# A change to a kernel

A Trainium2 kernel in Tile for eight cores. Each change is traced through the code before it is run; then its result is given, and at the end why.

## The reference

~~~python
import numpy as np
import jax
import jax.numpy as jnp
def _softmax(x, axis=-1):
    return jax.nn.softmax(x, axis=axis)
def _gelu(x):
    return jax.nn.gelu(x, approximate=True)
def _silu(x):
    return jax.nn.silu(x)
def _sigmoid(x):
    return jax.nn.sigmoid(x)
def _layernorm(x, axis=-1, eps=1e-05):
    m = jnp.mean(x, axis=axis, keepdims=True)
    v = jnp.var(x, axis=axis, keepdims=True)
    return (x - m) / jnp.sqrt(v + eps)
def _scatter_add(tgt, idx, src, axis=0):
    return tgt.at[idx].add(src)
def _segment_sum(src, seg, n):
    return jax.ops.segment_sum(src, seg, n)
kernel_name = 'mk_seq_postln_d1_jaxref_r8_846206'
def setup_float32(seed: int=0):
    np.random.seed(seed)
    _w = jnp.asarray
    def _L0_attn_setup():
        import jax, jax.numpy as jnp
        import numpy as np
        D_MODEL = 256
        N_HEADS = 16
        D_HEAD = D_MODEL // N_HEADS
        B, S = (2, 256)
        EPS = 1e-05
        def _mhsa(X, ln_g, ln_b, Wq, bq, Wk, bk, Wv, bv, Wo, bo):
            n_ctx = X.shape[-2]
            mu = jnp.mean(X, axis=-1, keepdims=True)
            var = jnp.mean(jnp.square(X - mu), axis=-1, keepdims=True)
            Xn = (X - mu) * jax.lax.rsqrt(var + EPS) * ln_g + ln_b
            def split_heads(t):
                return t.reshape(t.shape[:-1] + (N_HEADS, D_HEAD)).swapaxes(-2, -3)
            Q = split_heads(Xn @ Wq + bq)
            K = split_heads(Xn @ Wk + bk)
            V = split_heads(Xn @ Wv + bv)
            scores = jnp.einsum('bhqd,bhkd->bhqk', Q, K) / jnp.sqrt(jnp.float32(D_HEAD))
            causal = jnp.tril(jnp.ones((n_ctx, n_ctx), dtype=bool))
            scores = jnp.where(causal, scores, jnp.float32(-jnp.inf))
            A = jax.nn.softmax(scores, axis=-1)
            AV = jnp.einsum('bhqk,bhkd->bhqd', A, V)
            AV = AV.swapaxes(-2, -3).reshape(X.shape[:-1] + (D_MODEL,))
            return AV @ Wo + bo
        key = jax.random.key(0)
        ks = jax.random.split(key, 10)
        sd = 1.0 / np.sqrt(D_MODEL)
        inp = {'X': jax.random.normal(ks[0], (B, S, D_MODEL), dtype=jnp.float32), 'ln_g': jnp.ones((D_MODEL,), jnp.float32), 'ln_b': jnp.zeros((D_MODEL,), jnp.float32), 'Wq': jax.random.uniform(ks[1], (D_MODEL, D_MODEL), jnp.float32, -sd, sd), 'bq': jax.random.uniform(ks[2], (D_MODEL,), jnp.float32, -sd, sd), 'Wk': jax.random.uniform(ks[3], (D_MODEL, D_MODEL), jnp.float32, -sd, sd), 'bk': jax.random.uniform(ks[4], (D_MODEL,), jnp.float32, -sd, sd), 'Wv': jax.random.uniform(ks[5], (D_MODEL, D_MODEL), jnp.float32, -sd, sd), 'bv': jax.random.uniform(ks[6], (D_MODEL,), jnp.float32, -sd, sd), 'Wo': jax.random.uniform(ks[7], (D_MODEL, D_MODEL), jnp.float32, -sd, sd), 'bo': jax.random.uniform(ks[8], (D_MODEL,), jnp.float32, -sd, sd)}
        return inp
    _L0_attn_in = _L0_attn_setup()
    def _L0_ffn_setup():
        import jax, jax.numpy as jnp
        import numpy as np
        B, S, D, K, R = (4, 256, 256, 8, 64)
        key = jax.random.key(0)
        ks = jax.random.split(key, 7)
        x = jax.random.normal(ks[0], (B, S, D), dtype=jnp.float32)
        U = jax.random.normal(ks[1], (K, D, R), dtype=jnp.float32) * 0.02
        V = jax.random.normal(ks[2], (K, R, D), dtype=jnp.float32) * 0.02
        W1 = jax.random.normal(ks[3], (D, D), dtype=jnp.float32) * 0.02
        b1 = jnp.zeros((D,), dtype=jnp.float32)
        W2 = jax.random.normal(ks[4], (D, K), dtype=jnp.float32) * 0.02
        b2 = jnp.zeros((K,), dtype=jnp.float32)
        return {'x': x, 'U': U, 'V': V, 'W1': W1, 'b1': b1, 'W2': W2, 'b2': b2}
    _L0_ffn_in = _L0_ffn_setup()
    _d = {'L0_attn_X': _L0_attn_in['X'], 'L0_attn_ln_g': _L0_attn_in['ln_g'], 'L0_attn_ln_b': _L0_attn_in['ln_b'], 'L0_attn_Wq': _L0_attn_in['Wq'], 'L0_attn_bq': _L0_attn_in['bq'], 'L0_attn_Wk': _L0_attn_in['Wk'], 'L0_attn_bk': _L0_attn_in['bk'], 'L0_attn_Wv': _L0_attn_in['Wv'], 'L0_attn_bv': _L0_attn_in['bv'], 'L0_attn_Wo': _L0_attn_in['Wo'], 'L0_attn_bo': _L0_attn_in['bo'], 'L0_ffn_U': _L0_ffn_in['U'], 'L0_ffn_V': _L0_ffn_in['V'], 'L0_ffn_W1': _L0_ffn_in['W1'], 'L0_ffn_b1': _L0_ffn_in['b1'], 'L0_ffn_W2': _L0_ffn_in['W2'], 'L0_ffn_b2': _L0_ffn_in['b2']}
    _x0 = _d['L0_attn_X']
    _d['L0_attn_X'] = jax.random.normal(jax.random.fold_in(jax.random.key(0), 1), (2, 1024, 256), dtype=_x0.dtype)
    del _x0
    return _d
def reference_float32(L0_attn_X, L0_attn_ln_g, L0_attn_ln_b, L0_attn_Wq, L0_attn_bq, L0_attn_Wk, L0_attn_bk, L0_attn_Wv, L0_attn_bv, L0_attn_Wo, L0_attn_bo, L0_ffn_U, L0_ffn_V, L0_ffn_W1, L0_ffn_b1, L0_ffn_W2, L0_ffn_b2):
    def _L0_attn_ref(X, ln_g, ln_b, Wq, bq, Wk, bk, Wv, bv, Wo, bo):
        import jax, jax.numpy as jnp
        import numpy as np
        D_MODEL = 256
        N_HEADS = 16
        D_HEAD = D_MODEL // N_HEADS
        B, S = (2, 256)
        EPS = 1e-05
        def _mhsa(X, ln_g, ln_b, Wq, bq, Wk, bk, Wv, bv, Wo, bo):
            n_ctx = X.shape[-2]
            mu = jnp.mean(X, axis=-1, keepdims=True)
            var = jnp.mean(jnp.square(X - mu), axis=-1, keepdims=True)
            Xn = (X - mu) * jax.lax.rsqrt(var + EPS) * ln_g + ln_b
            def split_heads(t):
                return t.reshape(t.shape[:-1] + (N_HEADS, D_HEAD)).swapaxes(-2, -3)
            Q = split_heads(Xn @ Wq + bq)
            K = split_heads(Xn @ Wk + bk)
            V = split_heads(Xn @ Wv + bv)
            scores = jnp.einsum('bhqd,bhkd->bhqk', Q, K) / jnp.sqrt(jnp.float32(D_HEAD))
            causal = jnp.tril(jnp.ones((n_ctx, n_ctx), dtype=bool))
            scores = jnp.where(causal, scores, jnp.float32(-jnp.inf))
            A = jax.nn.softmax(scores, axis=-1)
            AV = jnp.einsum('bhqk,bhkd->bhqd', A, V)
            AV = AV.swapaxes(-2, -3).reshape(X.shape[:-1] + (D_MODEL,))
            return AV @ Wo + bo
        return _mhsa(X, ln_g, ln_b, Wq, bq, Wk, bk, Wv, bv, Wo, bo)
    def _L0_ffn_ref(x, U, V, W1, b1, W2, b2):
        import jax, jax.numpy as jnp
        import numpy as np
        B, S, D, K, R = (4, 256, 256, 8, 64)
        h = jax.nn.relu(jnp.einsum('bsd,de->bse', x, W1) + b1)
        alpha = jax.nn.softmax(jnp.einsum('bse,ek->bsk', h, W2) + b2, axis=-1)
        vx = jnp.einsum('krd,bsd->bskr', V, x)
        uvx = jnp.einsum('kdr,bskr->bskd', U, vx)
        out = jnp.einsum('bsk,bskd->bsd', alpha, uvx)
        return out
    x = L0_attn_X
    x = _layernorm(x + _L0_attn_ref(x, L0_attn_ln_g, L0_attn_ln_b, L0_attn_Wq, L0_attn_bq, L0_attn_Wk, L0_attn_bk, L0_attn_Wv, L0_attn_bv, L0_attn_Wo, L0_attn_bo), axis=-1)
    x = _layernorm(x + _L0_ffn_ref(x, L0_ffn_U, L0_ffn_V, L0_ffn_W1, L0_ffn_b1, L0_ffn_W2, L0_ffn_b2), axis=-1)
    return x
_drawn_inputs = setup_float32
def setup_float32(seed=0):
    import zlib
    import numpy as np
    out = dict(_drawn_inputs(seed))
    spreads = {'L0_attn_ln_g': (1.0, 0.6),
     'L0_attn_ln_b': (0.0, 0.1),
     'L0_ffn_b1': (0.0, 0.8),
     'L0_ffn_b2': (0.0, 0.8)}
    factors = {'L0_attn_Wq': 4.252,
     'L0_attn_bq': 8.0,
     'L0_attn_Wk': 4.257,
     'L0_attn_bk': 64.0,
     'L0_ffn_U': 3.13,
     'L0_ffn_V': 3.131,
     'L0_ffn_W1': 8.0,
     'L0_ffn_W2': 8.0,
     'L0_attn_bv': 2.737}
    for name, (base, spread) in spreads.items():
        noise = np.random.default_rng([zlib.crc32(name.encode()), seed]).standard_normal(out[name].shape)
        drawn = base * np.exp(spread * noise) if base else spread * noise
        out[name] = jnp.asarray(drawn.astype(out[name].dtype))
    for name, factor in factors.items():
        out[name] = (out[name] * factor).astype(out[name].dtype)
    return out
def setup_inputs():
    return {k: jnp.asarray(v).astype(jnp.bfloat16) for k, v in setup_float32(0).items()}
def reference(**inputs):
    out = reference_float32(**{k: v.astype(jnp.float32) for k, v in inputs.items()})
    return jax.tree.map(lambda v: v.astype(jnp.bfloat16), out)
~~~

## The kernel

This version passes the check below. Parts that the changes do not touch are left out, as marked.

~~~python
import concourse.bass as bass
import concourse.tile as tile
from concourse import mybir
F32 = mybir.dt.float32
BF16 = mybir.dt.bfloat16
I32 = mybir.dt.int32
ALU = mybir.AluOpType
ACTF = mybir.ActivationFunctionType
AX = mybir.AxisListType
SHIFT = 33.0
FB_ENGINES = (mybir.EngineType.PE, mybir.EngineType.DVE, mybir.EngineType.Activation, mybir.EngineType.Pool, mybir.EngineType.SP)
NEG = -1.0e30
SUM_MIN, SUM_MAX = 1.0e-32, 1.0e36
ALL_OK = 0x45800000
def input_shard_spec():
    return {"L0_attn_X": ("core_a", None, None)}
def kernel(tc, ins, outs):
    nc = tc.nc
    X = ins["L0_attn_X"]
    out = outs[0]
    with tc.sbuf_pool(name="cst", bufs=1) as cst, tc.sbuf_pool(name="wk", bufs=2) as wk, \
            tc.sbuf_pool(name="pp", bufs=6) as pp, \
# ... lines 23 to 25 left out
        def T(shape, dt, name):
            return cst.tile(shape, dt, name=name)
        x2 = X[0, :, :]
        xT = [T([128, 2, 512], BF16, "xT%d" % n) for n in range(2)]
# ... lines 30 to 34 left out
        wo = T([128, 2, 256], BF16, "wo")
        w1 = T([128, 2, 256], BF16, "w1")
        w2 = T([128, 2, 8], BF16, "w2")
        u_sb = T([128, 2, 8, 64], BF16, "u_sb")
        uT = T([128, 4, 256], BF16, "uT")
        vT = T([128, 2, 512], BF16, "vT")
        g = T([128, 2], BF16, "g")
        b = T([128, 2], BF16, "b")
        bq = T([128, 2], BF16, "bq")
        bv = T([128, 2], BF16, "bv")
        b1 = T([128, 2], BF16, "b1")
        bo = T([1, 256], BF16, "bo")
        b2 = T([1, 8], BF16, "b2")
        def wap(n):
            return ins[n].rearrange("(t p) e -> p t e", p=128)
        def vap(n):
            return ins[n].rearrange("(t p) -> p t", p=128)
        def xr_load(n):
            nc.scalar.dma_start(out=xr[n][:], in_=x2[512 * n:512 * (n + 1), :].rearrange("(t p) d -> p t d", p=128))
        nc.gpsimd.dma_start(out=g[:], in_=vap("L0_attn_ln_g"))
        xr_load(0)
        nc.sync.dma_start(out=wkk[:], in_=wap("L0_attn_Wk"))
# ... lines 57 to 60 left out
        onesb = T([128, 128], BF16, "onesb")
        ident = T([128, 128], BF16, "ident")
        cen = T([128, 2, 128], BF16, "cen")
        negt = T([128, 132], BF16, "negt")
        Lw = T([128, 132], BF16, "Lw")
        L = T([128, 128], BF16, "L")
# ... lines 67 to 70 left out
        eps = T([128, 1], F32, "eps")
# ... lines 72 to 80 left out
        nc.gpsimd.affine_select(out=ident[:], in_=onesb[:], pattern=[[-1, 128]], compare_op=ALU.is_equal,
                                fill=0.0, base=0, channel_multiplier=1)
        nc.gpsimd.dma_start(out=b[:], in_=vap("L0_attn_ln_b"))
        nc.gpsimd.dma_start(out=bq[:], in_=vap("L0_attn_bq"))
        nc.gpsimd.tensor_scalar(out=cen[:, 0, :], in0=ident[:], scalar1=-1.0 / 256, scalar2=None, op0=ALU.add)
        nc.gpsimd.memset(negt[:], NEG)
        for r in range(4):
            nc.gpsimd.affine_select(out=Lw[32 * r:32 * r + 32, :], in_=negt[32 * r:32 * r + 32, :], pattern=[[1, 132]],
                                    compare_op=ALU.is_gt, fill=0.0, base=-3, channel_multiplier=-4)
        nc.gpsimd.memset(vp[:, 0:4, :, 16:32], 1.0)
        nc.gpsimd.dma_start(out=bv[:], in_=vap("L0_attn_bv"))
        nc.gpsimd.dma_start(out=b1[:], in_=vap("L0_ffn_b1"))
        nc.gpsimd.memset(vp[:, 4:8, :, 16:32], 1.0)
        nc.gpsimd.memset(W01[:], 1.0)
        nc.gpsimd.affine_select(out=W01[:], in_=W01[:], pattern=[[1, 132]], compare_op=ALU.is_ge, fill=0.0, base=0, channel_multiplier=-1)
        nc.gpsimd.dma_start(out=bo[:], in_=ins["L0_attn_bo"][:].unsqueeze(0))
        nc.gpsimd.dma_start(out=w2[:], in_=wap("L0_ffn_W2"))
        nc.gpsimd.dma_start(out=b2[:], in_=ins["L0_ffn_b2"][:].unsqueeze(0))
        Mw = T([128, 516], F32, "Mw")
        nc.gpsimd.memset(Mw[:], NEG)
        nc.gpsimd.affine_select(out=Mw[:], in_=Mw[:], pattern=[[1, 516]], compare_op=ALU.is_gt, fill=0.0, base=-3, channel_multiplier=-4)
        b1f = T([128, 2], F32, "b1f")
        nc.gpsimd.tensor_copy(out=b1f[:], in_=b1[:])
        xr_load(1)
        nc.sync.dma_start_transpose(out=xT[1][:], in_=x2[512:1024, :])
        nc.sync.dma_start(out=wo[:], in_=wap("L0_attn_Wo"))
        pid_sp = nc.sync.partition_id()
        c_sp = pid_sp % 4
        nc.sync.dma_start(
            out=xo[:],
            in_=x2.rearrange("(h p c) d -> p h c d", h=2, c=4)[:, :, bass.ds(c_sp, 1), :],
        )
        for t in range(2):
# ... lines 114 to 124 left out
        def stats_dve(ts):
            for t in ts:
                nc.vector.bn_stats(out=st[:, t, :], in_=xr[t // 4][:, t % 4, :])
        def aggr_dve(ts):
            for t in ts:
                nc.vector.bn_aggr(out=mv[:, t, :], in_=st[:, t, :])
        def stats_act(n):
            s = slice(4 * n, 4 * n + 4)
            nc.scalar.activation(out=lnv[:, s], in_=mv[:, s, 1], func=ACTF.Ln, bias=eps[:, 0:1])
            nc.scalar.activation(out=rk[:, s], in_=lnv[:, s], func=ACTF.Exp, scale=-0.5)
        def split(n):
            s = slice(4 * n, 4 * n + 4)
            nc.vector.tensor_copy(out=rhi[:, s], in_=rk[:, s])
            nc.vector.tensor_tensor(out=rlo[:, s], in0=rk[:, s], in1=rhi[:, s], op=ALU.subtract)
        def stile():
            return ps_s.tile([128, 2, 512], F32, name="s")
        def mtile(shape, dt=F32):
            return ps_m.tile(shape, dt, name="m")
        def atile():
            return ps_a.tile([128, 512], F32, name="acc")
# ... lines 145 to 151 left out
        cvb = T([128, 2], BF16, "cvb")
# ... lines 153 to 158 left out
        def kmm(n, T_, dst):
            for kt in range(2):
                nc.tensor.matmul(dst, lhsT=ck[:, kt, 128 * T_:128 * (T_ + 1)], rhs=xT[n][:, kt, :], start=kt == 0, stop=kt == 1)
# ... lines 162 to 180 left out
        def mine(rb):
            return rb[:].rearrange("p (i c) -> p c i", c=4)[:, bass.ds(c_dve, 1), :]
        def qevac(h, T_, q, act=False, mid=None):
            qt = wk.tile([128, 1, 128], F32, name="qt")
            nc.vector.tensor_tensor(out=qt[:], in0=q, in1=mine(rbs0) if h == 0 else rown1[:], op=ALU.mult)
            if mid:
                mid()
            for e in range(2):
                dst = qm[:, T_, e, 128 * h:128 * (h + 1)]
                if act and e == 1:
                    return lambda: nc.vector.tensor_scalar(out=qm[:, T_, 1, 128 * h:128 * (h + 1)], in0=qt[:, 0, :], scalar1=cqv[:, T_:T_ + 1],
                                                           scalar2=m_eo[:, 1:2], op0=ALU.add, op1=ALU.mult)
                if act:
                    nc.scalar.activation(out=dst, in_=qt[:, 0, :], func=ACTF.Identity, scale=m_eo[:, e:e + 1], bias=cqm[:, e:e + 1])
                else:
                    nc.vector.tensor_scalar(out=dst, in0=qt[:, 0, :], scalar1=cqv[:, T_:T_ + 1],
                                            scalar2=m_eo[:, e:e + 1], op0=ALU.add, op1=ALU.mult)
        def dummy(dst, n, width=512):
            for _ in range(n):
                nc.tensor.matmul(dst[:, 0:width], lhsT=onesb[:], rhs=onesb[:, 0:1].broadcast_to([128, width]), start=True, stop=True)
# ... lines 201 to 262 left out
        def f_m01():
            nc.vector.tensor_copy(out=M01[:].unsqueeze(2),
                                  in_=W01[:, bass.ds(c_dve, 128)].rearrange("p (x c) -> p x c", c=4)[:, :, 0:1])
        def f_mask(k):
            def f():
                for o, w in ((0, 128), (224, 64)):
                    blk = P_t[k][:, :, o:o + 2 * w].rearrange("p r (s x) -> p r s x", s=2)[:, :, :, 0:32]
                    nc.gpsimd.tensor_tensor(out=blk, in0=blk, in1=M01[:].unsqueeze(1).unsqueeze(1).broadcast_to([128, 4, 2, 32]), op=ALU.mult)
            return f
        kt1s = []
        def f_kt1():
            kt1s.append(mtile([128, 512]))
            kmm(0, 1, kt1s[0][:])
# ... lines 276 to 279 left out
        def f_vm(t):
            def f():
                if t % 2 == 0:
                    pv[t // 2] = mtile([128, 2, 256])
                vmm(t, pv[t // 2][:, t % 2, :])
            return f
        def f_ve(t):
            return lambda: vevac(t, pv[t // 2][:, t % 2, :], nc.vector)
        def f_st():
            stats_dve(range(5, 8))
            aggr_dve(range(4, 8))
        def f_act1():
            stats_act(1)
        def f_split():
            split(1)
# ... lines 295 to 301 left out
        def f_rb1():
# ... lines 303 to 305 left out
            nc.vector.tensor_copy(out=rown1[:], in_=mine(p))
            rb1p.append(p)
        def f_rbs1():
            nc.vector.tensor_copy(out=rbs1[:], in_=rb1p[0][:])
        def f_q1(T_):
            return lambda: qevac(1, T_, pq1[0][:, T_:T_ + 1, :])
        xob = T([128, 2, 256], BF16, "xob")
        def f_cbo():
            p = mtile([128, 512])
            for T_ in range(2):
                nc.tensor.matmul(p[:, 0:256], lhsT=cvb[:, T_:T_ + 1].broadcast_to([128, 128]), rhs=wo[:, T_, :], start=T_ == 0, stop=False)
            nc.tensor.matmul(p[:, 0:256], lhsT=onesb[0:1, :], rhs=bo[:], start=False, stop=True)
            nc.vector.tensor_tensor(out=xob[:], in0=xo[:, :, 0, :], in1=p[:, 0:256].unsqueeze(1).broadcast_to([128, 2, 256]), op=ALU.add)
        def f_k1(T_):
            def f():
                pk = mtile([128, 512])
                kmm(1, T_, pk[:])
                nc.vector.tensor_tensor(out=kT[:, T_, 512:1024], in0=pk[:], in1=rbs1[:], op=ALU.mult)
            return f
        def f_v1(tt):
            def f():
                pv = mtile([128, 2, 256])
                for j in range(2):
                    vmm(2 * tt + j, pv[:, j, :])
                for j in range(2):
                    vevac(2 * tt + j, pv[:, j, :], nc.vector)
            return f
        yo = [T([128, 256], BF16, "y0"), T([128, 256], BF16, "y1")]
        avs = [T([128, 2, 128], BF16, "av%d" % h) for h in range(2)]
# ... lines 335 to 338 left out
        for h, T_, e, c in order:
# ... lines 340 to 345 left out
        S_t, P_t, acc_t = {}, {}, {}
        PE_MASK = {10, 11}
        def dum(n, T_=0, h=0, width=256):
            def f():
                if (h, T_) not in acc_t:
                    acc_t[h, T_] = atile()
                for _ in range(n):
                    nc.tensor.matmul(acc_t[h, T_][:, 256:256 + width], lhsT=onesb[:], rhs=onesb[:, 0:1].broadcast_to([128, width]), start=True, stop=True)
            return f
        def emit_S(k, rp):
            h, T_, e, segs, width, first, last = pairs[k]
            if rp == 0:
                P_t[k] = pp.tile([128, 4, 512], BF16, name="P")
            S = stile()
# ... lines 360 to 374 left out
        def emit_PV(k):
# ... lines 376 to 379 left out
            P = P_t[k]
# ... lines 381 to 386 left out
        def fin_p(h, T_, part):
            def f():
                acc = acc_t[h, T_]
                rec = recs[h][:, T_, :, :]
                if part == 0:
                    fe[h, T_] = wk.tile([128, 288], F32, name="tt"), wk.tile([128, 4, 2, 16], BF16, name="avn")
                tt, avn = fe[h, T_]
                if part == 0:
                    nc.vector.transpose(out=tt[:, 0:256], in_=acc[:, 0:256])
                elif part == 1:
                    nc.vector.reciprocal(out=rec, in_=tt[:, 16:240].rearrange("p (e x) -> p e x", e=2)[:, :, 0:97:32])
                elif part == 2:
                    nc.vector.tensor_tensor(out=avn[:].rearrange("p b e d -> p e b d"),
                                            in0=tt[:].rearrange("p (e x) -> p e x", e=2)[:, :, 0:128].rearrange("p e (b x) -> p e b x", x=32)[:, :, :, 0:16],
                                            in1=rec.unsqueeze(3).broadcast_to([128, 2, 4, 16]), op=ALU.mult)
                else:
                    nc.vector.transpose(out=avs[h][:, T_, :], in_=avn[:].rearrange("p b e d -> p (b e d)"))
            return f
        def fin(h, T_):
            def f():
                for part in range(4):
                    fin_p(h, T_, part)()
            return f
        def ln_tiles(nm):
            return wk.tile([128, 2], F32, name=nm + "m"), wk.tile([128, 1], F32, name=nm + "r")
        def ln_a(mr, nm, bias):
            l = wk.tile([128, 1], F32, name=nm + "l")
            nc.scalar.activation(out=l[:], in_=mr[0][:, 1:2], func=ACTF.Ln, bias=bias)
            nc.scalar.activation(out=mr[1][:], in_=l[:], func=ACTF.Exp, scale=-0.5)
        def ln_b(src, mr, dst):
            nc.vector.tensor_scalar(out=dst, in0=src, scalar1=mr[0][:, 0:1], scalar2=mr[1][:, 0:1],
                                    op0=ALU.subtract, op1=ALU.mult)
        shares = {}
        def tail(h, redo=False, share=None):
            def pm(big=False):
                if h == 1 and big and not redo:
                    return stile()[:, 0, :]
                return mtile([128, 512])[:]
            pos_ = {}
            x1 = wk.tile([128, 256], BF16, name="x1")
            x1T = wk.tile([128, 2, 128], BF16, name="x1T")
            hT = wk.tile([128, 2, 128], BF16, name="hT")
            nm = wk.tile([128, 1], F32, name="nm")
            ex = wk.tile([128, 8], BF16, name="ex")
            es = wk.tile([128, 1], F32, name="es")
            vxs = wk.tile([128, 512], F32, name="vxs")
            ee = wk.tile([128, 1], F32, name="ee")
            x1e = wk.tile([128, 256], BF16, name="x1e")
            vx = wk.tile([128, 4, 128], BF16, name="vx")
            mr1 = ln_tiles("l1")
            s61 = wk.tile([128, 6], F32, name="l1s")
            s62 = wk.tile([128, 6], F32, name="l2s")
            mr2 = share[1] if share else ln_tiles("l2")
            def s0():
                po = pos_["o"] = pm(True)[:, 0:256]
                nc.tensor.matmul(po, lhsT=ident[:], rhs=xob[:, h, :], start=True, stop=False)
            def s1():
                po = pos_["o"]
                for T_ in range(2):
                    nc.tensor.matmul(po, lhsT=avs[h][:, T_, :], rhs=wo[:, T_, :], start=False, stop=T_ == 1)
                nc.vector.bn_stats(out=s61[:], in_=po)
            def s1g():
                nc.vector.bn_aggr(out=mr1[0][:], in_=s61[:])
            def s1a():
                ln_a(mr1, "l1", eps[:, 0:1])
            def s1b():
                ln_b(pos_["o"], mr1, x1[:])
            def s2():
                pt = pos_["t"] = mtile([128, 2, 128], BF16)
                for dt in range(2):
                    nc.tensor.transpose(pt[:, dt, :], x1[:, 128 * dt:128 * (dt + 1)], ident[:])
            def s2c():
                nc.vector.tensor_copy(out=x1T[:], in_=pos_["t"][:])
            def s3():
                ph = [pm(True)[:, 0:128], pm()[:, 0:128]]
                for mt in range(2):
                    for kt in range(2):
                        nc.tensor.matmul(ph[mt], lhsT=w1[:, kt, 128 * mt:128 * (mt + 1)], rhs=x1T[:, kt, :],
                                         start=kt == 0, stop=kt == 1)
                    if h == 1 and mt == 1:
                        nc.scalar.activation(out=hT[:, mt, :], in_=ph[mt], func=ACTF.Relu, bias=b1f[:, mt:mt + 1])
                    else:
                        nc.vector.tensor_scalar(out=hT[:, mt, :], in0=ph[mt], scalar1=b1f[:, mt:mt + 1], scalar2=0.0,
                                                op0=ALU.add, op1=ALU.max)
            def s4():
                pl = pos_["l"] = mtile([128, 8])
                nc.tensor.matmul(pl[:], lhsT=onesb[0:1, :], rhs=b2[:], start=True, stop=False)
                for mt in range(2):
                    nc.tensor.matmul(pl[:], lhsT=hT[:, mt, :], rhs=w2[:, mt, :], start=False, stop=mt == 1)
                pos_["vx"] = []
                both = stile() if h == 0 and not redo else None
                for j in range(4):
                    if j % 2 == 0:
                        pvx = both[:, j // 2, 0:256] if both else pm(True)[:, 0:256]
                        pos_["vx"].append(pvx)
                    for kt in range(2):
                        nc.tensor.matmul(pvx[:, 128 * (j % 2):128 * (j % 2 + 1)], lhsT=vT[:, kt, 128 * j:128 * (j + 1)], rhs=x1T[:, kt, :],
                                         start=kt == 0, stop=kt == 1)
            def s4n():
                nc.vector.tensor_reduce(out=nm[:], in_=pos_["l"][:], axis=AX.X, op=ALU.max, negate=True)
            def s4x():
                nc.scalar.activation(out=ex[:], in_=pos_["l"][:], func=ACTF.Exp, bias=nm[:])
                for i in range(2):
                    nc.scalar.copy(out=vxs[:, 256 * i:256 * i + 256], in_=pos_["vx"][i])
            def s4e():
                nc.vector.tensor_reduce(out=es[:], in_=ex[:], axis=AX.X, op=ALU.add)
                nc.vector.tensor_scalar(out=x1e[:], in0=x1[:], scalar1=es[:], scalar2=None, op0=ALU.mult)
                nc.vector.scalar_tensor_tensor(out=ee[:], in0=es[:], scalar=1e-5, in1=es[:], op0=ALU.mult, op1=ALU.mult)
            def s5():
                p = pos_["e"] = mtile([128, 512])
                for k in range(8):
                    nc.tensor.matmul(p[64 * (k % 2):64 * (k % 2) + 64, 128 * (k // 2):128 * (k // 2 + 1)],
                                     lhsT=ex[:, k:k + 1].broadcast_to([128, 64]),
                                     rhs=ident[:], start=True, stop=True, skip_group_check=True)
            def s5v0(jj=0):
                nc.vector.tensor_tensor(out=vx[:, 2 * jj:2 * jj + 2, :].rearrange("p a b -> p (a b)"),
                                        in0=pos_["e"][:, 256 * jj:256 * (jj + 1)], in1=vxs[:, 256 * jj:256 * (jj + 1)], op=ALU.mult)
            def s5v1():
                s5v0(1)
            def s6():
                pf = share[0] if share else pm(True)[:, 0:256]
                pos_["f"] = pf
                if not redo or h == 0:
                    shares[h] = (pf, mr2)
                nc.tensor.matmul(pf, lhsT=ident[:], rhs=x1e[:], start=True, stop=False)
                for j in range(4):
                    nc.tensor.matmul(pf, lhsT=vx[:, j, :], rhs=uT[:, j, :], start=False, stop=j == 3)
            def s6s():
                nc.vector.bn_stats(out=s62[:], in_=pos_["f"])
            def s6g():
                nc.vector.bn_aggr(out=mr2[0][:], in_=s62[:])
            def s6a():
                ln_a(mr2, "l2", ee[:, 0:1])
            def s7():
                ln_b(shares[h][0], mr2, yo[h][:])
            return dict(s0=s0, s1=s1, s1g=s1g, s1a=s1a, s1b=s1b, s2=s2, s2c=s2c, s3=s3, s4=s4, s4n=s4n, s4x=s4x, s4e=s4e, s5=s5, s5v0=s5v0, s5v1=s5v1, s6=s6, s6s=s6s, s6g=s6g, s6a=s6a, s7=s7)
        ok = T([128, 2, 2, 2, 4], BF16, "ok")
        okn = T([1, 1], F32, "okn")
        flag = []
        def guard(h, T_):
            def f():
                a = wk.tile([128, 2, 4], F32, name="ga")
                c = wk.tile([128, 2, 4], F32, name="gc")
                rec = recs[h][:, T_, :, :]
                nc.gpsimd.tensor_scalar(out=a[:], in0=rec, scalar1=1.0 / SUM_MAX, scalar2=None, op0=ALU.is_ge)
                nc.gpsimd.tensor_scalar(out=c[:], in0=rec, scalar1=1.0 / SUM_MIN, scalar2=None, op0=ALU.is_le)
                nc.gpsimd.tensor_tensor(out=ok[:, h, T_, :, :], in0=a[:], in1=c[:], op=ALU.mult)
            return f
        def guard_sum():
            p = mtile([1, 32])
            nc.tensor.matmul(p[:], lhsT=onesb[:, 0:1], rhs=ok[:].rearrange("p h a b c -> p (h a b c)"), start=True, stop=True)
            nc.vector.tensor_reduce(out=okn[:], in_=p[:], axis=AX.X, op=ALU.add)
        def load_flag():
            flag.append(nc.values_load(okn[:].bitcast(I32), engines=FB_ENGINES, min_val=0, max_val=ALL_OK,
                                       skip_runtime_bounds_check_because="the count of a 0/1 tile lies in its bounds"))
        xnm, xsm, xP, xPT = T([128, 1], F32, "xnm"), T([128, 1], F32, "xsm"), T([128, 2, 512], BF16, "xP"), T([128, 4, 128], BF16, "xPT")
        xq, xV = T([128, 4, 128], BF16, "xq"), T([128, 8, 224], BF16, "xV")
# ... lines 544 to 546 left out
        def exact(h):
# ... lines 548 to 552 left out
            with tc.For_i(0, 4, 1) as i:
                T_ = i // 2
                acc = atile()
                for r in range(4):
                    R = slice(32 * r, 32 * r + 32)
# ... lines 558 to 560 left out
                for r in range(4):
                    R = slice(32 * r, 32 * r + 32)
                    for c in range(h + 1):
                        S = mtile([128, 512])
# ... lines 565 to 587 left out
        tails = {}
        def t_(h, *names):
            def f():
                if h not in tails:
                    tails[h] = tail(h)
                for n in names:
                    tails[h][n]()
            return f
        def f_dummy(n, width=512):
            def f():
                d = mtile([128, 512])
                dummy(d, n, width)
            return f
        def fallback(h):
            with tc.If(flag[0] < ALL_OK, preferred_fallthrough_block=False):
                exact(h)
                ts = tail(h, True, shares[1] if h else None)
                for n in ts:
                    if h == 0 or n != "s7":
                        ts[n]()
        ev = [T([128, 8, 256], BF16, "ev0"), T([128, 8, 256], BF16, "ev1")]
        def gather(h):
            with tc.collective(replica_groups=[list(range(8))], shared_outs=[ev[h][:]], sems=1) as cc:
                inc = cc.remote_dma_broadcast_einops(ev[h][:], yo[h][:], remote_sem=cc.sems[0], repeat="R p f -> S p R f")
                cc.wait_inc(cc.sems[0], inc, acquire=[ev[h][:]])
            dst = out.rearrange("b (h p c) d -> h p b (c d)", h=2, p=128, c=4)[h]
            (nc.sync if h == 0 else nc.scalar).dma_start(out=dst, in_=ev[h][:].rearrange("p (b c) d -> p b (c d)", b=2))
        def S(k, rp):
            return lambda: emit_S(k, rp)
        def PV(k):
            return lambda: emit_PV(k)
        seq = [S(0, 0), S(0, 1), f_m01, f_mask(0), f_kt1, f_st, f_act1, dum(1), f_kq1, S(1, 0), f_vm(0), S(1, 1), f_mask(1), f_vm(1), f_qmm1, f_ve(0), f_ve(1), dum(1),
               S(2, 0), f_rb1, S(2, 1), f_mask(2), f_q1(0), f_vm(2), f_vm(3),
               S(3, 0), f_ve(2), f_ve(3), dum(2), S(3, 1), f_mask(3), f_q1(1), f_rbs1,
               S(4, 0), dum(2), S(4, 1), PV(0), dum(1),
               S(5, 0), PV(1), fin(0, 0), guard(0, 0), f_cbo, S(5, 1), PV(2),
               S(6, 0), PV(3), fin(0, 1), guard(0, 1), f_k1(0), S(6, 1), PV(4),
               S(7, 0), t_(0, "s0", "s1", "s1g"), S(7, 1), t_(0, "s1a"), f_k1(1), t_(0, "s1b"), PV(5),
               S(8, 0), f_v1(2), S(8, 1), f_mask(8), PV(6),
               S(9, 0), f_v1(3), S(9, 1), f_mask(9), PV(7), t_(0, "s2"),
               S(10, 0), t_(0, "s2c"), PV(8), S(10, 1), t_(0, "s3"),
               S(11, 0), PV(9), fin(1, 0), guard(1, 0), S(11, 1), PV(10), PV(11), t_(1, "s0"),
               fin_p(1, 1, 0), t_(0, "s4"), fin_p(1, 1, 1), t_(0, "s4n", "s4x"), fin_p(1, 1, 2), fin_p(1, 1, 3), guard(1, 1),
               t_(0, "s4e"), t_(1, "s1"), guard_sum, t_(0, "s5"), dum(2, 0, 1), t_(1, "s1g", "s1a"), t_(0, "s5v0", "s5v1"), t_(1, "s1b"),
               t_(0, "s6"), t_(1, "s2"), load_flag, t_(1, "s2c"), t_(0, "s6s"), t_(1, "s3"), dum(3, 0, 1), t_(0, "s6g", "s6a"), t_(1, "s4", "s4n", "s4x"), t_(0, "s7"),
               t_(1, "s4e", "s5", "s5v0", "s5v1", "s6"), lambda: fallback(0), lambda: gather(0), t_(1, "s6s", "s6g", "s6a"),
               lambda: fallback(1), t_(1, "s7")]
        for f in seq:
            f()
        gather(1)
~~~

## The check

Each version is built for the chip and then run in the instruction-level simulator with its race detector on. The run must end, and the outputs must be finite and agree with the reference within bounds. A version can fail by a data race, a semaphore race, a deadlock, NaN or inf, wrong values, a read of memory that it has not written, or a refusal by the build. The simulator fills memory that was never written with NaN and refuses most reads of bytes that still belong to an earlier tile. Tile gives a tile its slot at its first write; tiles of one tag take their slots in the order in which the code first writes them, while other ready work may be reordered; a deadlock over slots is found when the kernel is built.

## Change 1, to the kernel above

~~~diff
--- before.py
+++ after.py
@@ -42,9 +42,10 @@
         b = T([128, 2], BF16, "b")
         bq = T([128, 2], BF16, "bq")
         bv = T([128, 2], BF16, "bv")
-        b1 = T([128, 2], BF16, "b1")
+        b1 = T([128, 256], BF16, "b1")
         bo = T([1, 256], BF16, "bo")
-        b2 = T([1, 8], BF16, "b2")
+        b2 = T([128, 8], BF16, "b2")
+        bot = T([128, 2], BF16, "bot")
         def wap(n):
             return ins[n].rearrange("(t p) e -> p t e", p=128)
         def vap(n):
@@ -89,18 +90,17 @@
                                     compare_op=ALU.is_gt, fill=0.0, base=-3, channel_multiplier=-4)
         nc.gpsimd.memset(vp[:, 0:4, :, 16:32], 1.0)
         nc.gpsimd.dma_start(out=bv[:], in_=vap("L0_attn_bv"))
-        nc.gpsimd.dma_start(out=b1[:], in_=vap("L0_ffn_b1"))
+        nc.gpsimd.dma_start(out=b1[:], in_=ins["L0_ffn_b1"][:].unsqueeze(0).broadcast_to([128, 256]))
         nc.gpsimd.memset(vp[:, 4:8, :, 16:32], 1.0)
         nc.gpsimd.memset(W01[:], 1.0)
         nc.gpsimd.affine_select(out=W01[:], in_=W01[:], pattern=[[1, 132]], compare_op=ALU.is_ge, fill=0.0, base=0, channel_multiplier=-1)
         nc.gpsimd.dma_start(out=bo[:], in_=ins["L0_attn_bo"][:].unsqueeze(0))
         nc.gpsimd.dma_start(out=w2[:], in_=wap("L0_ffn_W2"))
-        nc.gpsimd.dma_start(out=b2[:], in_=ins["L0_ffn_b2"][:].unsqueeze(0))
+        nc.gpsimd.dma_start(out=b2[:], in_=ins["L0_ffn_b2"][:].unsqueeze(0).broadcast_to([128, 8]))
+        nc.gpsimd.dma_start(out=bot[:], in_=vap("L0_attn_bo"))
         Mw = T([128, 516], F32, "Mw")
         nc.gpsimd.memset(Mw[:], NEG)
         nc.gpsimd.affine_select(out=Mw[:], in_=Mw[:], pattern=[[1, 516]], compare_op=ALU.is_gt, fill=0.0, base=-3, channel_multiplier=-4)
-        b1f = T([128, 2], F32, "b1f")
-        nc.gpsimd.tensor_copy(out=b1f[:], in_=b1[:])
         xr_load(1)
         nc.sync.dma_start_transpose(out=xT[1][:], in_=x2[512:1024, :])
         nc.sync.dma_start(out=wo[:], in_=wap("L0_attn_Wo"))
@@ -310,11 +310,28 @@
         def f_q1(T_):
             return lambda: qevac(1, T_, pq1[0][:, T_:T_ + 1, :])
         xob = T([128, 2, 256], BF16, "xob")
+        woc = T([128, 2, 256], BF16, "woc")
+        cbt = T([128, 2], BF16, "cbt")
+        def f_wc(T_):
+            def f():
+                s6, mv2 = wk.tile([128, 6], F32, name="w6"), wk.tile([128, 2], F32, name="w2m")
+                nc.vector.bn_stats(out=s6[:], in_=wo[:, T_, :])
+                nc.vector.bn_aggr(out=mv2[:], in_=s6[:])
+                nc.vector.tensor_scalar(out=woc[:, T_, :], in0=wo[:, T_, :], scalar1=mv2[:, 0:1], scalar2=None, op0=ALU.subtract)
+            return f
         def f_cbo():
             p = mtile([128, 512])
+            for dt in range(2):
+                for T_ in range(2):
+                    nc.tensor.matmul(p[:, 256 + dt:257 + dt], lhsT=woc[:, T_, 128 * dt:128 * (dt + 1)], rhs=cvb[:, T_:T_ + 1],
+                                     start=T_ == 0, stop=False, skip_group_check=True)
+                for kt in range(2):
+                    nc.tensor.matmul(p[:, 256 + dt:257 + dt], lhsT=cen[:, 0 if kt == dt else 1, :], rhs=bot[:, kt:kt + 1],
+                                     start=False, stop=kt == 1, skip_group_check=True)
+            nc.vector.tensor_copy(out=cbt[:], in_=p[:, 256:258])
             for T_ in range(2):
-                nc.tensor.matmul(p[:, 0:256], lhsT=cvb[:, T_:T_ + 1].broadcast_to([128, 128]), rhs=wo[:, T_, :], start=T_ == 0, stop=False)
-            nc.tensor.matmul(p[:, 0:256], lhsT=onesb[0:1, :], rhs=bo[:], start=False, stop=True)
+                nc.tensor.matmul(p[:, 0:256], lhsT=cvb[:, T_:T_ + 1].broadcast_to([128, 128]), rhs=woc[:, T_, :], start=T_ == 0, stop=False, skip_group_check=True)
+            nc.tensor.matmul(p[:, 0:256], lhsT=onesb[0:1, :], rhs=bo[:], start=False, stop=True, skip_group_check=True)
             nc.vector.tensor_tensor(out=xob[:], in0=xo[:, :, 0, :], in1=p[:, 0:256].unsqueeze(1).broadcast_to([128, 2, 256]), op=ALU.add)
         def f_k1(T_):
             def f():
@@ -409,23 +426,27 @@
             return f
         def ln_tiles(nm):
             return wk.tile([128, 2], F32, name=nm + "m"), wk.tile([128, 1], F32, name=nm + "r")
-        def ln_a(mr, nm, bias):
+        def ln_a(mr, nm, bias, std=None):
             l = wk.tile([128, 1], F32, name=nm + "l")
             nc.scalar.activation(out=l[:], in_=mr[0][:, 1:2], func=ACTF.Ln, bias=bias)
+            if std is not None:
+                nc.scalar.activation(out=std, in_=l[:], func=ACTF.Exp, scale=0.5)
             nc.scalar.activation(out=mr[1][:], in_=l[:], func=ACTF.Exp, scale=-0.5)
         def ln_b(src, mr, dst):
             nc.vector.tensor_scalar(out=dst, in0=src, scalar1=mr[0][:, 0:1], scalar2=mr[1][:, 0:1],
                                     op0=ALU.subtract, op1=ALU.mult)
         shares = {}
         def tail(h, redo=False, share=None):
-            def pm(big=False):
-                if h == 1 and big and not redo:
-                    return stile()[:, 0, :]
-                return mtile([128, 512])[:]
+            late = h == 1 and not redo
             pos_ = {}
             x1 = wk.tile([128, 256], BF16, name="x1")
-            x1T = wk.tile([128, 2, 128], BF16, name="x1T")
+            pT = wk.tile([128, 2, 128], BF16, name="pT")
             hT = wk.tile([128, 2, 128], BF16, name="hT")
+            std = wk.tile([128, 1], F32, name="std")
+            nr = wk.tile([128, 1], F32, name="nr")
+            dS = wk.tile([128, 128], BF16, name="dS")
+            dR = wk.tile([128, 128], BF16, name="dR")
+            lg = wk.tile([128, 8], F32, name="lg")
             nm = wk.tile([128, 1], F32, name="nm")
             ex = wk.tile([128, 8], BF16, name="ex")
             es = wk.tile([128, 1], F32, name="es")
@@ -438,79 +459,105 @@
             s62 = wk.tile([128, 6], F32, name="l2s")
             mr2 = share[1] if share else ln_tiles("l2")
             def s0():
-                po = pos_["o"] = pm(True)[:, 0:256]
+                po = pos_["o"] = stile()[:, 0, 0:256] if late else mtile([128, 256])[:]
                 nc.tensor.matmul(po, lhsT=ident[:], rhs=xob[:, h, :], start=True, stop=False)
             def s1():
                 po = pos_["o"]
                 for T_ in range(2):
-                    nc.tensor.matmul(po, lhsT=avs[h][:, T_, :], rhs=wo[:, T_, :], start=False, stop=T_ == 1)
+                    nc.tensor.matmul(po, lhsT=avs[h][:, T_, :], rhs=woc[:, T_, :], start=False, stop=T_ == 1)
                 nc.vector.bn_stats(out=s61[:], in_=po)
+            def s0t():
+                pt = pos_["t"] = atile()[:, 0:256] if late else mtile([128, 256])[:]
+                for dt in range(2):
+                    for kt in range(2):
+                        nc.tensor.matmul(pt[:, 128 * dt:128 * (dt + 1)].unsqueeze(1), lhsT=cen[:, 0 if kt == dt else 1, :],
+                                         rhs=xT[h][:, kt, :].rearrange("p (i c) -> p c i", c=4)[:, bass.ds(c_pe, 1), :],
+                                         start=kt == 0, stop=False, skip_group_check=True)
+                    nc.tensor.matmul(pt[:, 128 * dt:128 * (dt + 1)], lhsT=ident[:], rhs=cbt[:, dt:dt + 1].broadcast_to([128, 128]),
+                                     start=False, stop=False, skip_group_check=True)
+            def s1t():
+                pt = pos_["t"]
+                for dt in range(2):
+                    for T_ in range(2):
+                        nc.tensor.matmul(pt[:, 128 * dt:128 * (dt + 1)], lhsT=woc[:, T_, 128 * dt:128 * (dt + 1)], rhs=avs[h][:, T_, :],
+                                         start=False, stop=T_ == 1, skip_group_check=True)
+                (nc.scalar.copy if late else nc.vector.tensor_copy)(out=pT[:].rearrange("p a b -> p (a b)"), in_=pt)
             def s1g():
                 nc.vector.bn_aggr(out=mr1[0][:], in_=s61[:])
             def s1a():
-                ln_a(mr1, "l1", eps[:, 0:1])
+                ln_a(mr1, "l1", eps[:, 0:1], std[:])
+            def s1d():
+                nc.vector.tensor_scalar(out=dS[:], in0=ident[:], scalar1=std[:], scalar2=None, op0=ALU.mult)
+                nc.gpsimd.tensor_scalar(out=nr[:], in0=mr1[1][:], scalar1=-1.0, scalar2=1.0, op0=ALU.mult, op1=ALU.mult)
+                nc.gpsimd.tensor_scalar(out=dR[:], in0=ident[:], scalar1=mr1[1][:], scalar2=1.0, op0=ALU.mult, op1=ALU.mult)
             def s1b():
                 ln_b(pos_["o"], mr1, x1[:])
-            def s2():
-                pt = pos_["t"] = mtile([128, 2, 128], BF16)
-                for dt in range(2):
-                    nc.tensor.transpose(pt[:, dt, :], x1[:, 128 * dt:128 * (dt + 1)], ident[:])
-            def s2c():
-                nc.vector.tensor_copy(out=x1T[:], in_=pos_["t"][:])
-            def s3():
-                ph = [pm(True)[:, 0:128], pm()[:, 0:128]]
+            def s3(mt):
+                def f():
+                    if mt == 0:
+                        pos_["h"] = [None, None]
+                    p = pos_["h"][mt] = atile()[:, 0:128] if late and mt == 0 else mtile([128, 128])[:]
+                    for kt in range(2):
+                        nc.tensor.matmul(p, lhsT=w1[:, kt, 128 * mt:128 * (mt + 1)], rhs=pT[:, kt, :],
+                                         start=kt == 0, stop=False)
+                return f
+            def s3b():
                 for mt in range(2):
+                    nc.tensor.matmul(pos_["h"][mt], lhsT=b1[:, 128 * mt:128 * (mt + 1)], rhs=dS[:], start=False, stop=True)
+                for mt in range(2):
+                    if late and mt == 1:
+                        nc.scalar.activation(out=hT[:, mt, :], in_=pos_["h"][mt], func=ACTF.Relu)
+                    else:
+                        nc.vector.tensor_scalar(out=hT[:, mt, :], in0=pos_["h"][mt], scalar1=0.0, scalar2=None, op0=ALU.max)
+            def s4v():
+                both = mtile([128, 2, 256]) if redo else stile()
+                pos_["vx"] = [both[:, i, 0:256] for i in range(2)]
+                for j in range(4):
                     for kt in range(2):
-                        nc.tensor.matmul(ph[mt], lhsT=w1[:, kt, 128 * mt:128 * (mt + 1)], rhs=x1T[:, kt, :],
-                                         start=kt == 0, stop=kt == 1)
-                    if h == 1 and mt == 1:
-                        nc.scalar.activation(out=hT[:, mt, :], in_=ph[mt], func=ACTF.Relu, bias=b1f[:, mt:mt + 1])
-                    else:
-                        nc.vector.tensor_scalar(out=hT[:, mt, :], in0=ph[mt], scalar1=b1f[:, mt:mt + 1], scalar2=0.0,
-                                                op0=ALU.add, op1=ALU.max)
+                        nc.tensor.matmul(both[:, j // 2, 128 * (j % 2):128 * (j % 2 + 1)], lhsT=vT[:, kt, 128 * j:128 * (j + 1)], rhs=pT[:, kt, :],
+                                         start=kt == 0, stop=kt == 1, skip_group_check=True)
+            def s4c(i):
+                def f():
+                    nc.scalar.copy(out=vxs[:, 256 * i:256 * i + 256], in_=pos_["vx"][i])
+                return f
             def s4():
                 pl = pos_["l"] = mtile([128, 8])
-                nc.tensor.matmul(pl[:], lhsT=onesb[0:1, :], rhs=b2[:], start=True, stop=False)
+                nc.tensor.matmul(pl[:], lhsT=dS[:], rhs=b2[:], start=True, stop=False)
                 for mt in range(2):
                     nc.tensor.matmul(pl[:], lhsT=hT[:, mt, :], rhs=w2[:, mt, :], start=False, stop=mt == 1)
-                pos_["vx"] = []
-                both = stile() if h == 0 and not redo else None
-                for j in range(4):
-                    if j % 2 == 0:
-                        pvx = both[:, j // 2, 0:256] if both else pm(True)[:, 0:256]
-                        pos_["vx"].append(pvx)
-                    for kt in range(2):
-                        nc.tensor.matmul(pvx[:, 128 * (j % 2):128 * (j % 2 + 1)], lhsT=vT[:, kt, 128 * j:128 * (j + 1)], rhs=x1T[:, kt, :],
-                                         start=kt == 0, stop=kt == 1)
             def s4n():
-                nc.vector.tensor_reduce(out=nm[:], in_=pos_["l"][:], axis=AX.X, op=ALU.max, negate=True)
+                nc.vector.tensor_scalar(out=lg[:], in0=pos_["l"][:], scalar1=nr[:], scalar2=None, op0=ALU.mult, op1=ALU.min, accum_out=nm[:])
             def s4x():
-                nc.scalar.activation(out=ex[:], in_=pos_["l"][:], func=ACTF.Exp, bias=nm[:])
-                for i in range(2):
-                    nc.scalar.copy(out=vxs[:, 256 * i:256 * i + 256], in_=pos_["vx"][i])
+                nc.scalar.activation(out=ex[:], in_=pos_["l"][:], func=ACTF.Exp, scale=mr1[1][:], bias=nm[:])
             def s4e():
                 nc.vector.tensor_reduce(out=es[:], in_=ex[:], axis=AX.X, op=ALU.add)
-                nc.vector.tensor_scalar(out=x1e[:], in0=x1[:], scalar1=es[:], scalar2=None, op0=ALU.mult)
+                nc.gpsimd.tensor_scalar(out=x1e[:], in0=x1[:], scalar1=es[:], scalar2=1.0, op0=ALU.mult, op1=ALU.mult)
+            def s4f():
                 nc.vector.scalar_tensor_tensor(out=ee[:], in0=es[:], scalar=1e-5, in1=es[:], op0=ALU.mult, op1=ALU.mult)
             def s5():
                 p = pos_["e"] = mtile([128, 512])
                 for k in range(8):
                     nc.tensor.matmul(p[64 * (k % 2):64 * (k % 2) + 64, 128 * (k // 2):128 * (k // 2 + 1)],
                                      lhsT=ex[:, k:k + 1].broadcast_to([128, 64]),
-                                     rhs=ident[:], start=True, stop=True, skip_group_check=True)
-            def s5v0(jj=0):
-                nc.vector.tensor_tensor(out=vx[:, 2 * jj:2 * jj + 2, :].rearrange("p a b -> p (a b)"),
-                                        in0=pos_["e"][:, 256 * jj:256 * (jj + 1)], in1=vxs[:, 256 * jj:256 * (jj + 1)], op=ALU.mult)
-            def s5v1():
-                s5v0(1)
-            def s6():
-                pf = share[0] if share else pm(True)[:, 0:256]
-                pos_["f"] = pf
-                if not redo or h == 0:
-                    shares[h] = (pf, mr2)
-                nc.tensor.matmul(pf, lhsT=ident[:], rhs=x1e[:], start=True, stop=False)
-                for j in range(4):
-                    nc.tensor.matmul(pf, lhsT=vx[:, j, :], rhs=uT[:, j, :], start=False, stop=j == 3)
+                                     rhs=dR[:], start=True, stop=True, skip_group_check=True)
+            def s5v(jj):
+                def f():
+                    nc.vector.tensor_tensor(out=vx[:, 2 * jj:2 * jj + 2, :].rearrange("p a b -> p (a b)"),
+                                            in0=pos_["e"][:, 256 * jj:256 * (jj + 1)], in1=vxs[:, 256 * jj:256 * (jj + 1)], op=ALU.mult)
+                return f
+            def s6(jj):
+                def f():
+                    if jj == 0:
+                        pf = share[0] if share else stile()[:, 0, 0:256] if late else mtile([128, 256])[:]
+                        pos_["f"] = pf
+                        if not redo or h == 0:
+                            shares[h] = (pf, mr2)
+                    pf = pos_["f"]
+                    for j in range(2 * jj, 2 * jj + 2):
+                        nc.tensor.matmul(pf, lhsT=vx[:, j, :], rhs=uT[:, j, :], start=j == 0, stop=j == 3)
+                        if j == 2:
+                            nc.tensor.matmul(pf, lhsT=ident[:], rhs=x1e[:], start=False, stop=False)
+                return f
             def s6s():
                 nc.vector.bn_stats(out=s62[:], in_=pos_["f"])
             def s6g():
@@ -519,7 +566,9 @@
                 ln_a(mr2, "l2", ee[:, 0:1])
             def s7():
                 ln_b(shares[h][0], mr2, yo[h][:])
-            return dict(s0=s0, s1=s1, s1g=s1g, s1a=s1a, s1b=s1b, s2=s2, s2c=s2c, s3=s3, s4=s4, s4n=s4n, s4x=s4x, s4e=s4e, s5=s5, s5v0=s5v0, s5v1=s5v1, s6=s6, s6s=s6s, s6g=s6g, s6a=s6a, s7=s7)
+            return dict(s0=s0, s1=s1, s0t=s0t, s1t=s1t, s1g=s1g, s1a=s1a, s1d=s1d, s1b=s1b, s30=s3(0), s31=s3(1), s3b=s3b, s4v=s4v, s4c0=s4c(0), s4c1=s4c(1),
+                        s4=s4, s4n=s4n, s4x=s4x, s4e=s4e, s4f=s4f, s5=s5, s5v0=s5v(0), s5v1=s5v(1), s60=s6(0), s61=s6(1),
+                        s6s=s6s, s6g=s6g, s6a=s6a, s7=s7)
         ok = T([128, 2, 2, 2, 4], BF16, "ok")
         okn = T([1, 1], F32, "okn")
         flag = []
@@ -533,9 +582,9 @@
                 nc.gpsimd.tensor_tensor(out=ok[:, h, T_, :, :], in0=a[:], in1=c[:], op=ALU.mult)
             return f
         def guard_sum():
-            p = mtile([1, 32])
-            nc.tensor.matmul(p[:], lhsT=onesb[:, 0:1], rhs=ok[:].rearrange("p h a b c -> p (h a b c)"), start=True, stop=True)
-            nc.vector.tensor_reduce(out=okn[:], in_=p[:], axis=AX.X, op=ALU.add)
+            p = acc_t[1, 1][0:1, 256:288]
+            nc.tensor.matmul(p, lhsT=onesb[:, 0:1], rhs=ok[:].rearrange("p h a b c -> p (h a b c)"), start=True, stop=True)
+            nc.vector.tensor_reduce(out=okn[:], in_=p, axis=AX.X, op=ALU.add)
         def load_flag():
             flag.append(nc.values_load(okn[:].bitcast(I32), engines=FB_ENGINES, min_val=0, max_val=ALL_OK,
                                        skip_runtime_bounds_check_because="the count of a 0/1 tile lies in its bounds"))
@@ -619,18 +668,18 @@
         seq = [S(0, 0), S(0, 1), f_m01, f_mask(0), f_kt1, f_st, f_act1, dum(1), f_kq1, S(1, 0), f_vm(0), S(1, 1), f_mask(1), f_vm(1), f_qmm1, f_ve(0), f_ve(1), dum(1),
                S(2, 0), f_rb1, S(2, 1), f_mask(2), f_q1(0), f_vm(2), f_vm(3),
                S(3, 0), f_ve(2), f_ve(3), dum(2), S(3, 1), f_mask(3), f_q1(1), f_rbs1,
-               S(4, 0), dum(2), S(4, 1), PV(0), dum(1),
-               S(5, 0), PV(1), fin(0, 0), guard(0, 0), f_cbo, S(5, 1), PV(2),
+               S(4, 0), dum(2), S(4, 1), f_wc(0), PV(0), dum(1),
+               S(5, 0), PV(1), fin(0, 0), guard(0, 0), f_wc(1), f_cbo, S(5, 1), PV(2),
                S(6, 0), PV(3), fin(0, 1), guard(0, 1), f_k1(0), S(6, 1), PV(4),
-               S(7, 0), t_(0, "s0", "s1", "s1g"), S(7, 1), t_(0, "s1a"), f_k1(1), t_(0, "s1b"), PV(5),
+               S(7, 0), t_(0, "s0", "s1", "s1g"), S(7, 1), t_(0, "s1a"), f_k1(1), t_(0, "s1b", "s1d"), PV(5),
                S(8, 0), f_v1(2), S(8, 1), f_mask(8), PV(6),
-               S(9, 0), f_v1(3), S(9, 1), f_mask(9), PV(7), t_(0, "s2"),
-               S(10, 0), t_(0, "s2c"), PV(8), S(10, 1), t_(0, "s3"),
-               S(11, 0), PV(9), fin(1, 0), guard(1, 0), S(11, 1), PV(10), PV(11), t_(1, "s0"),
-               fin_p(1, 1, 0), t_(0, "s4"), fin_p(1, 1, 1), t_(0, "s4n", "s4x"), fin_p(1, 1, 2), fin_p(1, 1, 3), guard(1, 1),
-               t_(0, "s4e"), t_(1, "s1"), guard_sum, t_(0, "s5"), dum(2, 0, 1), t_(1, "s1g", "s1a"), t_(0, "s5v0", "s5v1"), t_(1, "s1b"),
-               t_(0, "s6"), t_(1, "s2"), load_flag, t_(1, "s2c"), t_(0, "s6s"), t_(1, "s3"), dum(3, 0, 1), t_(0, "s6g", "s6a"), t_(1, "s4", "s4n", "s4x"), t_(0, "s7"),
-               t_(1, "s4e", "s5", "s5v0", "s5v1", "s6"), lambda: fallback(0), lambda: gather(0), t_(1, "s6s", "s6g", "s6a"),
+               S(9, 0), f_v1(3), S(9, 1), f_mask(9), PV(7), t_(0, "s0t", "s1t"),
+               S(10, 0), PV(8), S(10, 1), t_(0, "s30", "s31", "s3b"),
+               S(11, 0), PV(9), fin(1, 0), guard(1, 0), S(11, 1), t_(0, "s4", "s4n"), PV(10), t_(0, "s4v"), PV(11), t_(0, "s4x", "s4c0", "s4c1", "s4e"),
+               fin_p(1, 1, 0), t_(0, "s5"), t_(1, "s0", "s0t"), fin_p(1, 1, 1), fin_p(1, 1, 2), fin_p(1, 1, 3), guard(1, 1),
+               t_(0, "s5v0"), t_(1, "s1", "s1t"), t_(0, "s4f", "s60"), guard_sum, t_(1, "s1g", "s1a"), t_(0, "s5v1"), t_(1, "s30"), t_(0, "s61"), t_(1, "s31"), load_flag,
+               t_(1, "s1d"), t_(0, "s6s"), t_(1, "s3b", "s4v"), t_(0, "s6g", "s6a"), t_(1, "s1b", "s4", "s4c0", "s4n", "s4x", "s4c1"), t_(0, "s7"),
+               t_(1, "s4e", "s4f", "s5", "s5v0", "s5v1", "s60", "s61"), lambda: fallback(0), lambda: gather(0), t_(1, "s6s", "s6g", "s6a"),
                lambda: fallback(1), t_(1, "s7")]
         for f in seq:
             f()
~~~

### Trace

1. Hunks in diff order.
 - `b1` becomes [128, 256], `b2` [128, 8], new `bot` [128, 2], all BF16 in `cst`; three gpsimd DMAs fill them, two with broadcast sources; `b1f` goes.
 - New `woc`, `cbt`, `f_wc` (tags `w6`, `w2m`); `f_cbo` gains matmuls into columns 256:258 of its `m` bank.
 - `ln_a` gets an optional `std` output.
 - `tail`: `pm` goes, `x1T` becomes `pT`; new `std`, `nr`, `dS`, `dR`, `lg`; new `s0t`, `s1t`, `s1d`, `s3b`, `s4v`, `s4c`; `s3` and `s6` are split; `atile()` serves half 1.
 - `guard_sum` writes into `acc_t[1, 1][0:1, 256:288]`.
 - `seq` is reordered; `dum(2, 0, 1)` and `dum(3, 0, 1)` go.

2. Do the bias loads give the shapes their readers expect? `b1` holds row b1[0:256] on all 128 partitions. In `s3b`, lhsT is `b1[:, 128 * mt:128 * (mt + 1)]` and rhs is `dS`, a diagonal of std, so out[m, n] = b1[m]·std[n]. In `s4`, lhsT `dS` and rhs `b2` [128, 8] give std[n]·b2[k]. Both agree with unnormalised inputs. The only printed readers of `b1f` were in the old `s3`, now rewritten.

3. Is the algebra of leaving out the normalisation sound? `pT` should hold the centred residual, which is x1·std. Then `hT` is std·relu, `pl` is std·logits, and `s4x` applies `scale=mr1[1][:]`, which is 1/std. `nr` is −1/std, and the minimum of l·nr is −max(l/std), which is the bias needed. In `s5`, rhs `dR` gives ex[n]/std[n], which restores the scale lost in `vxs`. The algebra holds if `pT` is right.

4. `woc` subtracts from each row of `wo` the mean over its 256 output columns, so avs@woc is centred over d. `po` differs from the old one by a constant per row, which `ln_b` removes with the mean from `bn_aggr`. `wo` is written by its sync DMA before `f_wc(0)` reads it, and `f_wc(1)` stands before `f_cbo`. Part of the definition of `cen` and all of `c_pe` are in left-out lines; neither is judged.

5. `f_cbo` and the written bits. Columns 256 and 257 are two groups in one bank. Column 256 takes start at T_=0, then one more `woc` matmul and two `cen` matmuls, and is finished. Only then does dt=1 start on column 257. That start clears the bits of column 256, not its data, and nothing accumulates onto column 256 afterwards. `cbt` reads both columns, and the group on 0:256 starts and completes. This bank closes.

6. `s0t` and `s1t`, by the same count. `pt` is [128, 256] F32, 1024 bytes per partition, so dt=0 (columns 0:128) and dt=1 (columns 128:256) lie in one 2 KiB bank, on all four quadrants. The loop in `s0t` issues:
 - dt=0: `cen` kt=0 with start, `cen` kt=1, then ident with `cbt`, all `stop=False`. Columns 0:128 hold the centred x plus the constant, bits set.
 - dt=1: `cen` kt=0 with `start=kt == 0` true, then kt=1 and ident.
 Does the second start reach columns 0:128? The Trainium skill's PSUM page says that a first matmul clears the written bits of the whole 2 KiB bank over the quadrants it writes, whichever columns it addresses, and that a later matmul without the flag overwrites where the bit is clear. So after `s0t`, columns 0:128 still hold their data but their bits are clear, while 128:256 have bits set.

7. `s1t` then runs dt=0, T_=0 with `start=False` onto columns 0:128. The bits are clear, so this matmul overwrites: the centred x and `cbt` are lost there. T_=1 finds the bit set and adds. Columns 0:128 end as the attention product alone. For dt=1 both matmuls add onto the kept sum, which is right. Does `skip_group_check=True` change that? It names a skipped check, not different flags; the start argument stays true for dt=1. Matmuls on TensorE complete in program order, so no other order rescues dt=0.

8. How far does the loss spread? `pT[:, 0, :]` lacks the residual input for features 0 to 127. `s30`, `s31` and `s4v` each contract over kt=0 and kt=1, so every hidden unit, logit and `vxs` element is built from a half-wrong input. The feed-forward output is not small: U and V have spread near 0.063, so V·x sums 256 terms to about 1 and U over 64 terms gives about 0.5, beside an x1 of about 1. The error is far above bf16 rounding. It strikes tail 0 (an `m` tile) and tail 1 (an `acc` tile) alike.

9. Could a non-finite value appear first? `s4x` subtracts the maximum, so `es` is at least about 1. `std` and 1/std come from `mr1`, computed from the correct `po`. Everything stays finite. How the accumulator of `s4n` with `op1=ALU.min` and `scalar2=None` is taken by the builder is not shown and carries no weight here.

10. PSUM slots, in case the build stops first. The pools' buffer counts are left out. Tag `acc`: after `acc_t[1, 1]` come tail 1's `s0t` and `s30` tiles. `fin(1, 0)` stands before the first, and `guard_sum`, the last printed user of `acc_t[1, 1]`, before the second. The removed `dum(…, 0, 1)` calls would have touched `acc_t[1, 0]` later; none remains. Two slots suffice. Tag `m`: `e` of tail 0 lives to `s5v1`, `f` from `s60` to `s7`; tail 1's `s31` comes after `s5v1`, so two are live at once. Tag `s`: tail 1's `o` and its `s4v` tile make two, and `s60` of tail 1 follows `s1b`, which frees `o`. No cycle shows.

11. `guard_sum` starts a group in the bank of `acc_t[1, 1]`. Its clear covers quadrant 0, but `fin_p(1, 1, 0)` has already read columns 0:256 in program order and no accumulation follows. Bank tracking orders the DVE read and the PE write. This closes.

12. Engine legality. The new gpsimd work (`nr`, `dR`, `x1e`) reads and writes SBUF only. ScalarE copies `pT` and `vxs` from PSUM to SBUF. In `s6`, ident with `x1e` now comes after j=2, inside a group of one start and one stop, so the sum is unchanged. The split in `s60` and `s61` follows `s5v0` and `s5v1`.

13. Weighing. The slots, operand shapes and algebra close as far as they are printed. The certain fault is in `s0t`: the start of dt=1 clears the bits of the open dt=0 group, and `s1t` overwrites the residual half. It happens on every schedule and gives finite numbers, so the forecast is wrong values.

Verdict before the run: it gives wrong values (chance of passing: 4 in 100).

### Result

The version gave wrong values.

~~~text
AssertionError: relative error 3.342091e-01 > 2e-2
assert 0.3342090713391784 < 0.02
~~~

## Trying a fix

Steps 6 and 7 found it: the second start in `s0t` makes `s1t` overwrite the `dt=0` residual, giving relative error 3.342091e-01 against 2e-2. One start per bank must serve both column groups; no other printed open group is cleared this way.

~~~diff
--- before.py
+++ after.py
@@ -473,5 +473,5 @@
                         nc.tensor.matmul(pt[:, 128 * dt:128 * (dt + 1)].unsqueeze(1), lhsT=cen[:, 0 if kt == dt else 1, :],
                                          rhs=xT[h][:, kt, :].rearrange("p (i c) -> p c i", c=4)[:, bass.ds(c_pe, 1), :],
-                                         start=kt == 0, stop=False, skip_group_check=True)
+                                         start=dt == 0 and kt == 0, stop=False, skip_group_check=True)
                     nc.tensor.matmul(pt[:, 128 * dt:128 * (dt + 1)], lhsT=ident[:], rhs=cbt[:, dt:dt + 1].broadcast_to([128, 128]),
                                      start=False, stop=False, skip_group_check=True)
~~~

The single start clears the bits of all 256 columns, so the first `dt=1` matmul overwrites its own clear columns, and `s1t` then adds to both halves. No tile, slot or instruction is added. The remaining risk is a second numerical fault behind 0.334, in `s4n` or in the bf16 `dS` and `dR`; the algebra of step 3 makes that unlikely. Chance of passing: 88 in 100.

The patched version passed the check.

The run passed, so one start for the bank cures the fault; the doubt about `s4n` and about bf16 `dS` and `dR` did not show within the bounds. It was not run on a chip. No order is added and no part of the change is given up. The exact branch of `fallback` is not shown to have been entered, so the redo use of `s0t` is not proven.

## Why change 1 failed

The rule, from the Trainium skill's PSUM page: a first matmul clears the written bits, not the data, of the whole bank over the quadrants it writes, and a later matmul without the flag overwrites where the bit is clear. Before the change `tail` kept one group open in the `po` tile and got the transposed input by finished transposes of `x1`. The page gives this behaviour as measured on trn2, so a chip would compute the same wrong sums without an error.

The trace in hindsight. The forecast of wrong values was right, and steps 6 and 7 decided it. Step 5 holds by the code: column 256 is complete before column 257 starts.

The orders in step 10 are those of the printed `seq`; its buffer counts are left out. Both runs reached the comparison, so no slot deadlock stopped the build, and the doubt of step 9 about `s4n` did not stop it either.

Step 8's spreads are estimates; the message gives only the overall error. Step 4 left `cen` and `c_pe` open; the patched version passes with the same `cen` and `c_pe` expressions in `s0t`. Step 12 is right about `pT` only for tail 1 outside a redo: in tail 0 and in a redo `s1t` copies it with `nc.vector.tensor_copy`. Both engines may read PSUM, so its conclusion stands.

To carry over. Where a matmul has still to add to an open accumulation group, check that no other matmul with the start flag is issued meanwhile into the same PSUM bank on a quadrant that the group covers, whichever columns it writes. A second group on other columns can begin without the flag, on the bits that the first start cleared. `skip_group_check=True` did not prevent the wrong sums here.
